# A change to a kernel

A Trainium2 kernel in Tile for eight cores. Each change is traced through the code before it is run; then its result is given, and at the end why.

## The kernel

This version passes the check below. Parts that the changes do not touch are left out, as marked.

~~~python
import contextlib
import numpy as np
import ml_dtypes
import concourse.bass as bass
from concourse import mybir
from concourse.dve_ops import TENSOR_TENSOR_REDUCE
from concourse.libnrt import CoreAddress, logical_to_physical_core_id
from concourse.replica_groups import get_dma_mask_from_physical
A = mybir.AluOpType
F = mybir.ActivationFunctionType
AX = mybir.AxisListType
f32 = mybir.dt.float32
f16 = mybir.dt.float16
bf16 = mybir.dt.bfloat16
GROUPS = [list(range(8))]
C8 = ("core_a", "core_b", "hbm")
def input_shard_spec():
    return {
        "x": (C8, None, None),
        "ctx_1024": (C8, None, None),
        "mask_Bx1x1xS2_ff0": (C8, None, None, None),
        "L1_ffn_gate_up_proj": (C8, None, None),
        "L1_ffn_down_proj": (C8, None, None),
    }
def _consts():
    p = np.arange(128)[:, None]
    c = np.arange(128)[None, :]
    ident = (p == c).astype(np.float32)
    kmask = 0.25 * (p // 16 == np.arange(8)[None, :])
    m2 = ((p >= 64) == (np.arange(32)[None, :] >= 16)).astype(np.float32)
    ind = np.zeros((128, 8, 128), np.float32)
    for j in range(8):
        ind[:, j, :] = -1.0 * ((p < 96) & (p % 32 == 1 + 2 * j + (c >= 64)))
    ones = np.ones((128, 128), np.float32)
    tri = (p < c).astype(np.float32)
    return np.concatenate([ident, kmask, m2, ind.reshape(128, -1), ones, tri], 1).astype(ml_dtypes.bfloat16)
def kernel(tc, ins, outs):
# ... lines 38 to 41 left out
    NCST = cst.shape[1]
    with tc.tile_pool(name="wp", bufs=1) as wp, tc.tile_pool(name="sp", bufs=1) as sp, \
            tc.tile_pool(name="tp", bufs=2) as tp, contextlib.ExitStack() as front:
        ps = front.enter_context(tc.tile_pool(name="ps", bufs=2, space=bass.MemoryType.PSUM))
        order = {}
        def seq(i):
            e = i.ins.engine
            if e in order:
                tc.add_manual_dep(i.ins, order[e].ins.name, mybir.DependencyInfo(mybir.DependencyClass.NoSync, mybir.DependencyReason.DATA))
            order[e] = i
            return i
        class InOrder:
            def __init__(self, eng):
                self.eng = eng
            def __getattr__(self, name):
                f = getattr(self.eng, name)
                return lambda *a, **k: seq(f(*a, **k))
        V, S, T, G = InOrder(nc.vector), InOrder(nc.scalar), InOrder(nc.tensor), InOrder(nc.gpsimd)
        def psS(dt=f32, n=1024):
            return ps.tile([128, n], dt, name="psS", tag="S", bufs=2)
        def psA(dt=f32, n=512):
            return ps.tile([128, n], dt, name="psA", tag="a", bufs=3)
        def psW(dt=f32, n=512):
            return ps.tile([128, n], dt, name="psW", tag="w", bufs=1)
        S.preload_act_table_set("natural_log_exp_and_others")
        xb = sp.tile([128, 4, 256], bf16, name="xb", tag="xh", bufs=3)
# ... lines 68 to 70 left out
        ck = sp.tile([128, 168], bf16, name="ck")
        nc.scalar.dma_start(out=ck[:], in_=cst[:, 0:168])
        cx = sp.tile([64, 256], bf16, name="cx")
        nc.sync.dma_start(out=cx[:], in_=ins["ctx_1024"].rearrange("b k d -> (b k) d"))
        wraw = [sp.tile([128, 4, 2, 256], bf16, name="wraw0", tag="wr0"), sp.tile([128, 6, 2, 256], bf16, name="wraw1", tag="wr1")]
        wtr = sp.tile([128, 4, 2, 256], bf16, name="wtr", tag="wtr")
        slots = {"L0_xattn_wk": (0, 0), "L0_xattn_wq": (0, 1), "L0_xattn_wv": (0, 2), "L0_xattn_wo": (0, 3), "L0_ffn_w_block": (1, 4),
                 "L1_xattn_Wk": (1, 0), "L1_xattn_Wq": (1, 1), "L1_xattn_Wv": (1, 2), "L1_xattn_Wo": (1, 3)}
        def load_w(name, eng):
            a, b = slots[name]
            t = wraw[a][:, b]
            eng.dma_start(out=t, in_=ins[name].rearrange("(a p) d -> p a d", p=128))
            return t
        def load_col(name, eng):
            t = wp.tile([128, 2], bf16, name="c_" + name)
            eng.dma_start(out=t[:], in_=ins[name].rearrange("(a p) -> p a", p=128))
            return t
        def load_row(name, eng):
            t = wp.tile([128, 256], bf16, name="r_" + name)
            eng.dma_start(out=t[:], in_=ins[name][:].unsqueeze(0).to_broadcast([128, 256]))
            return t
# ... lines 92 to 95 left out
        gur = sp.tile([128, 16, 256], bf16, name="gur", tag="pT", bufs=2)
# ... lines 97 to 99 left out
        wv0 = load_w("L0_xattn_wv", nc.sync)
        wo0 = load_w("L0_xattn_wo", nc.sync)
        ck2 = sp.tile([128, NCST - 168], bf16, name="ck2")
        nc.sync.dma_start(out=ck2[:], in_=cst[:, 168:NCST])
        mk = sp.tile([128, 64], bf16, name="mk")
# ... lines 105 to 107 left out
        xr = sp.tile([128, 4, 256], f32, name="xr0", tag="xf", bufs=5)
        x1 = sp.tile([128, 4, 256], f32, name="x1", tag="xf", bufs=5)
        dnr = sp.tile([128, 2, 1024], bf16, name="dnr", tag="xf", bufs=5)
        nc.sync.dma_start(out=dnr[:], in_=ins["L1_ffn_down_proj"].rearrange("e (a p) d -> p (e a) d", p=128))
        wr = load_row("L0_ffn_w_router", nc.sync)
        wk1 = load_w("L1_xattn_Wk", nc.sync)
        bk1 = load_col("L1_xattn_bk", nc.sync)
        wv1 = load_w("L1_xattn_Wv", nc.sync)
        wo1 = load_w("L1_xattn_Wo", nc.sync)
        bv1 = load_col("L1_xattn_bv", nc.sync)
        bo1 = load_row("L1_xattn_bo", nc.sync)
        gw = sp.tile([8, 256], bf16, name="gw")
        nc.sync.dma_start(out=gw[:], in_=ins["L1_ffn_gate_w"][:, :])
        wb = load_w("L0_ffn_w_block", nc.sync)
        wq1 = load_w("L1_xattn_Wq", nc.sync)
        bq1 = load_col("L1_xattn_bq", nc.sync)
        iota = sp.tile([128, 1024], f16, name="iota")
# ... lines 125 to 127 left out
        m2 = ck[:, 136:168]
        ind = ck2[:, 0:1024].rearrange("p (j c) -> p j c", j=8)
        ones = ck2[:, 1024:1152]
        tri = ck2[:, 1152:1280]
        eps = sp.tile([128, 1], f32, name="eps")
        V.memset(eps[:], 1e-5)
        msb = []
        for L in range(2):
            msb.append([])
            for h in range(2):
                t = sp.tile([128, 2, 128], bf16, name="ms%d%d" % (L, h))
                G.memset(t[:], 0.0)
                if L:
                    G.memset(t[:, :, 0:65:32], 1.0)
                msb[-1].append(t)
        ident16 = sp.tile([128, 128], f16, name="ident16")
        ident32 = sp.tile([128, 128], f32, name="ident32")
        m2f = sp.tile([128, 2], f32, name="m2f")
        G.tensor_copy(ident16[:], identb)
        G.tensor_copy(m2f[:], m2[:, 0:32:16])
        def cols_f32(b, name):
            t = sp.tile([128, 2], f32, name=name)
            G.tensor_copy(t[:], b[:])
            return t
        def evac(eng, dst, src):
            if eng is S:
                S.copy(dst, src)
            else:
                eng.tensor_copy(dst, src)
        def transpose_w(w, o, eng, pt):
            for k in range(2):
                for a in range(2):
                    T.transpose(pt[:, k * 256 + a * 128:k * 256 + (a + 1) * 128], w[:, a, k * 128:(k + 1) * 128], identb)
            evac(eng, o.rearrange("p a d -> p (a d)"), pt[:])
        def k_mm(wkT, pk):
            for hh in range(2):
                for k in range(2):
                    T.matmul(pk[:, hh * 64:hh * 64 + 64], lhsT=wkT[:, k, hh * 128:(hh + 1) * 128], rhs=cT[:, k, 0, :], start=(k == 0), stop=(k == 1))
        def spread(kbd, hh, kt, eng):
            eng.tensor_tensor(kbd[:, hh], kt[:].unsqueeze(1).to_broadcast([128, 8, 64]), kmask.unsqueeze(2).to_broadcast([128, 8, 64]), op=A.mult)
        def prep_v(L, wvT, pv):
            for k in range(2):
                T.matmul(pv[:, 0:256], lhsT=cT[:, k].rearrange("p r c -> p (r c)"), rhs=wvT[:, k, :], start=(k == 0), stop=(k == 1))
            vbd = wp.tile([128, 8, 34], f16, name="vbd%d" % L)
            G.tensor_copy(vbd[:, :, 32:34], m2[:, 0:32:16].unsqueeze(1).to_broadcast([128, 8, 2]))
            for i in range(2):
                S.activation(vbd[:, :, i * 16:(i + 1) * 16], pv[:, 0:256].rearrange("p (j c) -> p j c", j=8)[:, :, i * 16:(i + 1) * 16], F.Copy, scale=m2f[:, i:i + 1])
            return vbd
        def prep_b(L, woT, bv, bo, pb, eng):
            for k in range(2):
                T.matmul(pb[:, 0:256], lhsT=bv[:, k:k + 1].to_broadcast([128, 128]), rhs=woT[:, k, :], start=(k == 0), stop=False)
            T.matmul(pb[:, 0:256], lhsT=identb, rhs=bo[:], start=False, stop=True)
            bc = wp.tile([128, 256], f32, name="bc%d" % L)
            evac(eng, bc[:], pb[:, 0:256])
            return bc
        def stats(x, h, mv):
            sts = []
            for j in (2 * h, 2 * h + 1):
                sts.append(tp.tile([128, 6], f32, name="st", bufs=4))
                V.bn_stats(sts[-1][:], x[:, j, :])
            for i in range(2):
                V.bn_aggr(mv[:, 2 * h + i, :], sts[i][:])
        def rstd(mv, rs, a, b):
            S.activation(rs[:, a:b], mv[:, a:b, 1], F.Ln, bias=eps[:])
            S.activation(rs[:, a:b], rs[:, a:b], F.Exp, scale=-0.5)
        def nbias(mv, rs, nb, a, b):
            V.scalar_tensor_tensor(nb[:, a:b], mv[:, a:b, 0], -1.0, rs[:, a:b], A.mult, A.mult)
        def ln_tiles(name):
            return (sp.tile([128, 4, 2], f32, name="mv" + name), sp.tile([128, 4], f32, name="rs" + name),
                    sp.tile([128, 4], f32, name="nb" + name))
        def apply(o, x, rs, nb, j, eng):
            if eng is S:
                S.activation(o[:, j, :], x[:, j, :], F.Identity, bias=nb[:, j:j + 1], scale=rs[:, j:j + 1])
            else:
                eng.tensor_scalar(o[:, j, :], x[:, j, :], rs[:, j:j + 1], nb[:, j:j + 1], A.mult, A.add)
        def to_T(xn, o, h, eng):
            pt = psA(f16, 512)
            for k in range(2):
                for i in range(2):
                    T.transpose(pt[:, k * 256 + i * 128:k * 256 + (i + 1) * 128], xn[:, 2 * h + i, k * 128:(k + 1) * 128], ident16[:])
            evac(eng, o[:, :, h * 256:(h + 1) * 256], pt[:].rearrange("p (k c) -> p k c", k=2))
        def q_half(wqT, xT, qT, bqf, h):
            pq = (psA(), psW() if h else psA())
            for hh in range(2):
                for k in range(2):
                    T.matmul(pq[hh][:, 0:256], lhsT=wqT[:, k, hh * 128:(hh + 1) * 128], rhs=xT[:, k, h * 256:(h + 1) * 256], start=(k == 0), stop=(k == 1))
            S.activation(qT[:, 0, h * 256:(h + 1) * 256], pq[0][:, 0:256], F.Identity, bias=bqf[:, 0:1])
            V.tensor_scalar(qT[:, 1, h * 256:(h + 1) * 256], pq[1][:, 0:256], bqf[:, 1:2], None, A.add)
        def mask_mm(mrow):
            sc = psS()
            for hh in range(2):
                T.matmul(sc[:, hh * 512:(hh + 1) * 512], lhsT=ones, rhs=mrow, start=True, stop=False)
            return sc
        def score_mm(sc, qT, kbd, j, start):
            for hh in range(2):
                T.matmul(sc[:, hh * 512:(hh + 1) * 512], lhsT=qT[:, hh, j * 128:(j + 1) * 128], rhs=kbd[:, hh].rearrange("p h k -> p (h k)"), start=start, stop=True)
        def scores(qT, kbd, mrow, j):
            sc = psS() if mrow is None else mask_mm(mrow)
            score_mm(sc, qT, kbd, j, mrow is None)
            return sc
        def rowmax(o, sc):
            V.tensor_reduce(o, sc[:].rearrange("p (h k) -> p h k", h=16), axis=AX.X, op=A.max)
        def max_T(ms, mT, h, eng):
            pm = psA(bf16, 512)
            for i in range(2):
                T.transpose(pm[:, i * 128:(i + 1) * 128], ms[:, i, :], identb)
            evac(eng, mT[:, h * 256:(h + 1) * 256], pm[:, 0:256])
        def exps(kbd, qT, indL, mT, pT, h, hh):
            sT = psS()
            for i in range(4):
                o = sT[:, i * 256:(i + 1) * 256]
                T.matmul(o, lhsT=kbd[:, hh, 2 * i:2 * i + 2, :].rearrange("p h k -> p (h k)"), rhs=qT[:, hh, h * 256:(h + 1) * 256], start=True, stop=False)
                T.matmul(o, lhsT=indL[:, hh * 4 + i, :], rhs=mT[:, h * 256:(h + 1) * 256], start=False, stop=True)
            S.activation(pT[:, hh * 4:hh * 4 + 4, :].rearrange("p a c -> p (a c)"), sT[:], F.Exp)
        def pv_mm(pT, vbd, i):
            pc = psA()
            for jp in range(8):
                T.matmul(pc[:, jp * 34:(jp + 1) * 34], lhsT=pT[:, jp, i * 128:(i + 1) * 128], rhs=vbd[:, jp, :], start=True, stop=True)
            return pc[:, 0:272].rearrange("p (j c) -> p j c", j=8)
        def normalise(pcs, cn, h):
            rds = []
            for i in range(2):
                rds.append(tp.tile([128, 8, 2], f32, name="rdn"))
                V.reciprocal(rds[i][:], pcs[i][:, :, 32:34])
            for i in range(2):
                V.tensor_tensor(cn[:, 2 * h + i, :].rearrange("p (j s c) -> p j s c", j=8, s=2), pcs[i][:, :, 0:32].rearrange("p j (s c) -> p j s c", s=2), rds[i][:].unsqueeze(3).to_broadcast([128, 8, 2, 16]), op=A.mult)
        def o_mm(cT_, woT, h):
            po = psA()
            for i in range(2):
                for hh in range(2):
                    T.matmul(po[:, i * 256:(i + 1) * 256], lhsT=cT_[:, hh, (2 * h + i) * 128:(2 * h + i + 1) * 128], rhs=woT[:, hh, :], start=(hh == 0), stop=(hh == 1))
            return po
        def residual(xo, xres, po, h):
            V.tensor_tensor(xo[:, 2 * h:2 * h + 2, :].rearrange("p a d -> p (a d)"), po[:], xres[:, 2 * h:2 * h + 2, :].rearrange("p a d -> p (a d)"), op=A.add)
        mine = sp.tile([128, 4096], bf16, name="mine", tag="pT", bufs=2)
        mind = sp.tile([128, 2048], bf16, name="mind", tag="xf", bufs=5)
        every = sp.tile([128, 8, 4096], bf16, name="every", tag="every", bufs=1)
        everd = sp.tile([128, 8, 2048], bf16, name="everd")
        def expert_T(n):
            pt = psA(bf16, 1024)
            if n < 4:
                for k in range(2):
                    for i in range(4):
                        T.transpose(pt[:, k * 512 + i * 128:k * 512 + (i + 1) * 128], gur[:, 4 * n + i, k * 128:(k + 1) * 128], identb)
                S.copy(mine[:, n * 1024:(n + 1) * 1024], pt[:])
            else:
                n -= 4
                for q in (2 * n, 2 * n + 1):
                    for i in range(2):
                        for a in range(2):
                            c0 = (q % 2) * 512 + i * 256 + a * 128
                            T.transpose(pt[:, c0:c0 + 128], dnr[:, a, (q * 2 + i) * 128:(q * 2 + i + 1) * 128], identb)
                S.copy(mind[:, n * 1024:(n + 1) * 1024], pt[:])
        moe = contextlib.ExitStack()
        cc = moe.enter_context(tc.collective(replica_groups=GROUPS, shared_outs=[every[:], everd[:]], sems=3))
        def send(n, dst, src):
            inc = cc.remote_dma_broadcast_einops(dst, src, remote_sem=cc.sems[n], repeat="R p f -> S p R f")
            seq(cc.triggers[-1])
            return inc
        xn0 = sp.tile([128, 4, 256], f16, name="xn0", tag="xh", bufs=3)
        xT0 = sp.tile([128, 2, 512], f16, name="xT0", tag="xT", bufs=2)
# ... lines 289 to 293 left out
        pt = psA(bf16, 512)
        for k in range(2):
            T.transpose(pt[:, k * 128:k * 128 + 64], cx[:, k * 128:(k + 1) * 128], identb[0:64, 0:64])
        cT = sp.tile([128, 2, 2, 64], bf16, name="cT")
        nbias(mv, rs, nb, 0, 2)
        V.tensor_copy(cT[:], pt[:].rearrange("p (k c) -> p k c", k=4)[:, 0:2, 0:64].unsqueeze(2).to_broadcast([128, 2, 2, 64]))
        apply(xn0, xb, rs, nb, 0, V)
        apply(xn0, xb, rs, nb, 1, V)
        wk0T, wq0T, wv0T, wo0T = (wtr[:, i] for i in range(4))
        transpose_w(wk0, wk0T, S, psA(bf16, 512))
        transpose_w(wq0, wq0T, S, psW(bf16, 512))
        nbias(mv, rs, nb, 2, 4)
        pk = psA()
        k_mm(wk0T, pk)
        to_T(xn0, xT0, 0, S)
        apply(xn0, xb, rs, nb, 2, V)
        kbd0 = wp.tile([128, 2, 8, 64], f16, name="kbd0")
        kts = [sp.tile([128, 64], f32, name="kt%d" % i) for i in range(4)]
        for hh in (1, 0):
            V.tensor_scalar(kts[hh][:], pk[:, hh * 64:hh * 64 + 64], bk0[:, hh:hh + 1], None, A.add)
        spread(kbd0, 1, kts[1], G)
        bqf0 = cols_f32(bq0, "bqf0")
        apply(xn0, xb, rs, nb, 3, V)
        spread(kbd0, 0, kts[0], V)
        to_T(xn0, xT0, 1, V)
        qT0 = sp.tile([128, 2, 512], f16, name="qT0", tag="qT", bufs=1)
        q_half(wq0T, xT0, qT0, bqf0, 0)
        q_half(wq0T, xT0, qT0, bqf0, 1)
        sc = [scores(qT0, kbd0, None, 0), scores(qT0, kbd0, None, 1)]
        rowmax(msb[0][0][:, 0, 1:17], sc[0])
        rowmax(msb[0][0][:, 1, 1:17], sc[1])
        G.tensor_copy(ident32[:], identb)
        mf = sp.tile([128, 64], f32, name="mf")
        mh = sp.tile([128, 3, 64], bf16, name="mh")
        mr = sp.tile([128, 64], bf16, name="mr")
        ind1 = sp.tile([128, 8, 128], bf16, name="ind1")
        G.memset(mr[:], 0.0)
        G.tensor_scalar(mf[:], mk[:], -1e9, None, A.mult)
        G.tensor_copy(mh[:, 0, :], mf[:])
        G.tensor_tensor(mf[:], mf[:], mh[:, 0, :], op=A.subtract)
        G.tensor_copy(mh[:, 1, :], mf[:])
        G.tensor_tensor(mh[:, 2, :], mf[:], mh[:, 1, :], op=A.subtract)
        for r in range(3):
            G.tensor_copy(mr[32 * r:32 * r + 1, :], mh[32 * r:32 * r + 1, r, :])
        G.tensor_tensor(ind1[:].rearrange("p j (r k) -> p (j r) k", r=2), ind.rearrange("p j (r k) -> p (j r) k", r=2), mr[:].unsqueeze(1).to_broadcast([128, 16, 64]), op=A.add)
        expert_T(0)
        transpose_w(wv0, wv0T, S, psW(bf16, 512))
        sc.append(scores(qT0, kbd0, None, 2))
        rowmax(msb[0][1][:, 0, 1:17], sc[2])
        mT0 = sp.tile([128, 512], bf16, name="mT0", tag="mT")
        transpose_w(wo0, wo0T, S, psW(bf16, 512))
        max_T(msb[0][0], mT0, 0, S)
        expert_T(1)
        sc.append(scores(qT0, kbd0, None, 3))
        rowmax(msb[0][1][:, 1, 1:17], sc[3])
        vbd0 = prep_v(0, wv0T, psA())
        inc0 = send(0, every[:, :, 0:2048], mine[:, 0:2048])
        pT0 = [sp.tile([128, 8, 256], f16, name="pT0%d" % h, tag="pTh", bufs=2) for h in range(2)]
        exps(kbd0, qT0, ind, mT0, pT0[0], 0, 0)
        max_T(msb[0][1], mT0, 1, V)
        exps(kbd0, qT0, ind, mT0, pT0[0], 0, 1)
        bc0 = prep_b(0, wo0T, bv0, bo0, psA(), V)
        for j in range(4):
            G.tensor_tensor(xr[:, j, :], xb[:, j, :], bc0[:], op=A.add)
        kbd1 = wp.tile([128, 2, 8, 64], f16, name="kbd1")
        pk = psW()
        k_mm(wk1, pk)
        for hh in range(2):
            V.tensor_scalar(kts[2 + hh][:], pk[:, hh * 64:hh * 64 + 64], bk1[:, hh:hh + 1], None, A.add)
        exps(kbd0, qT0, ind, mT0, pT0[1], 1, 0)
        gst = sp.tile([8, 6], f32, name="gst")
        gmv = sp.tile([8, 2], f32, name="gmv")
        V.bn_stats(gst[:], gw[:])
        wst = sp.tile([128, 6], f32, name="wst")
        wmv = sp.tile([128, 2], f32, name="wmv")
        V.bn_stats(wst[:], wr[:])
        V.bn_aggr(gmv[:], gst[:])
        V.bn_aggr(wmv[:], wst[:])
        gwc = sp.tile([8, 256], f32, name="gwc")
        wrc = sp.tile([128, 256], f32, name="wrc")
        spread(kbd1, 0, kts[2], G)
        spread(kbd1, 1, kts[3], G)
        G.tensor_scalar(wrc[:], wr[:], wmv[:, 0:1], None, A.subtract)
        bqf1 = cols_f32(bq1, "bqf1")
        pcs = [pv_mm(pT0[0], vbd0, 0), pv_mm(pT0[0], vbd0, 1)]
        exps(kbd0, qT0, ind, mT0, pT0[1], 1, 1)
        V.tensor_scalar(gwc[:], gw[:], gmv[:, 0:1], None, A.subtract)
        gwT = sp.tile([128, 2, 16], f16, name="gwT")
        wgT = sp.tile([128, 2, 16], f16, name="wgT")
        gtmp = sp.tile([128, 2, 16], f32, name="gtmp")
        gt2 = sp.tile([128, 2, 16], f32, name="gt2")
        wo1T = wraw[1][:, 5]
        def gate_prep1():
            pg = psW()
            for k in range(2):
                T.transpose(pg[:, k * 8:k * 8 + 8], gwc[:, k * 128:(k + 1) * 128], ident32[0:8, 0:8])
            S.copy(gtmp[:, :, 0:8], pg[:, 0:16].rearrange("p (k c) -> p k c", k=2))
            G.tensor_copy(gwT[:, :, 0:8], gtmp[:, :, 0:8])
            G.tensor_tensor(gwT[:, :, 8:16], gtmp[:, :, 0:8], gwT[:, :, 0:8], op=A.subtract)
        def gate_prep2():
            pg = psW()
            for f in range(2):
                for k in range(2):
                    T.matmul(pg[:, f * 16:(f + 1) * 16], lhsT=wo1T[:, k, f * 128:(f + 1) * 128], rhs=gwT[:, k, :], start=(k == 0), stop=(k == 1))
            S.copy(gt2[:], pg[:, 0:32].rearrange("p (k c) -> p k c", k=2))
            G.tensor_tensor(gt2[:, :, 0:8], gt2[:, :, 0:8], gt2[:, :, 8:16], op=A.add)
            G.tensor_copy(wgT[:, :, 0:8], gt2[:, :, 0:8])
            G.tensor_tensor(wgT[:, :, 8:16], gt2[:, :, 0:8], wgT[:, :, 0:8], op=A.subtract)
        cn0 = sp.tile([128, 4, 256], f16, name="cn0", tag="xh", bufs=3)
        cTx0 = sp.tile([128, 2, 512], f16, name="cTx0", tag="cTx", bufs=1)
        normalise(pcs, cn0, 0)
        to_T(cn0, cTx0, 0, V)
        transpose_w(wo1, wo1T, S, psW(bf16, 512))
        expert_T(2)
        pcs = [pv_mm(pT0[1], vbd0, 0), pv_mm(pT0[1], vbd0, 1)]
        po0 = o_mm(cTx0, wo0T, 0)
        normalise(pcs, cn0, 1)
        gate_prep1()
        to_T(cn0, cTx0, 1, S)
        expert_T(3)
        residual(x1, xr, po0, 0)
        mv1, rs1, nb1 = ln_tiles("f")
        stats(x1, 0, mv1)
        rstd(mv1, rs1, 0, 2)
        po1 = o_mm(cTx0, wo0T, 1)
        inc1 = send(1, every[:, :, 2048:4096], mine[:, 2048:4096])
        raw = sp.tile([128, 4], f32, name="raw")
        def router(j):
            jk = tp.tile([128, 256], f32, name="jk", bufs=1)
            V.scalar_tensor_tensor(jk[:], x1[:, j, :], 1.0, wrc[:], A.mult, A.mult, accum_out=raw[:, j:j + 1])
        residual(x1, xr, po1, 1)
        xn1h = sp.tile([128, 4, 256], f16, name="xn1h", tag="xh", bufs=3)
        xT1 = sp.tile([128, 2, 512], f16, name="xT1", tag="xT", bufs=2)
        v1 = sp.tile([128, 4, 256], f32, name="v1", tag="xf", bufs=5)
        scr = sp.tile([128, 4], f32, name="scr")
        nscr = sp.tile([128, 4], f32, name="nscr")
        nbias(mv1, rs1, nb1, 0, 2)
        apply(xn1h, x1, rs1, nb1, 1, S)
        apply(xn1h, x1, rs1, nb1, 0, V)
        gate_prep2()
        stats(x1, 1, mv1)
        rstd(mv1, rs1, 2, 4)
        router(0)
        router(1)
        to_T(xn1h, xT1, 0, S)
        pbs = [psA(), psA()]
        def spread_scores(h):
            for p in pbs:
                for j in (2 * h, 2 * h + 1):
                    T.transpose(p[:, j * 128:(j + 1) * 128], scr[:, j:j + 1].to_broadcast([128, 128]), ident32[:])
        def block(h):
            ph = psS(f32, 512)
            for i in range(2):
                j = h * 2 + i
                for k in range(2):
                    T.matmul(ph[:, i * 256:(i + 1) * 256], lhsT=xT1[:, k, j * 128:(j + 1) * 128], rhs=wb[:, k, :], start=(k == 0), stop=(k == 1))
            return ph
        phs = [block(0)]
        nbias(mv1, rs1, nb1, 2, 4)
        apply(xn1h, x1, rs1, nb1, 3, S)
        S.preload_act_table_set("gelu_apprx_tanh_and_others")
        apply(xn1h, x1, rs1, nb1, 2, V)
        for j in (0, 1, 3, 2):
            G.tensor_tensor(v1[:, j, :], x1[:, j, :], xn1h[:, j, :], op=A.add)
        V.tensor_tensor(scr[:, 0:2], raw[:, 0:2], rs1[:, 0:2], op=A.mult)
        router(2)
        router(3)
        spread_scores(0)
        to_T(xn1h, xT1, 1, V)
        V.tensor_tensor(scr[:, 2:4], raw[:, 2:4], rs1[:, 2:4], op=A.mult)
        V.tensor_scalar(nscr[:], scr[:], -1.0, None, A.mult)
        spread_scores(1)
        phs.append(block(1))
        ges = [sp.tile([128, 2, 256], f32, name="ge%d" % h, tag="ge%d" % h) for h in range(2)]
        S.activation(ges[0][:].rearrange("p a d -> p (a d)"), phs[0][:], F.Gelu_apprx_tanh)
        rankv = sp.tile([128, 2], f32, name="rankv")
        ranks = sp.tile([128, 2], f32, name="ranks")
        sel = [sp.tile([128, 2], f32, name="sel%d" % h) for h in range(2)]
        for i in range(2):
            jk2 = sp.tile([128, 512], bf16, name="jk2%d" % i, tag="jk2")
            V.tensor_scalar(jk2[:], pbs[0][:], scr[:, i:i + 1], 0.0, A.is_gt, A.add, accum_out=rankv[:, i:i + 1])
        S.activation(ges[1][:].rearrange("p a d -> p (a d)"), phs[1][:], F.Gelu_apprx_tanh)
        for i in range(2):
            jk2 = sp.tile([128, 512], bf16, name="jk3%d" % i, tag="jk3")
            S.activation(jk2[:], pbs[1][:], F.Sign, bias=nscr[:, 2 + i:3 + i], accum_out=ranks[:, i:i + 1])
        S.preload_act_table_set("natural_log_exp_and_others")
        V.tensor_scalar(sel[0][:], rankv[:], 383.5, None, A.is_lt)
        bc1 = prep_b(1, wo1, bv1, bo1, psA(), S)
        x2 = sp.tile([128, 4, 256], f32, name="x2", tag="xf", bufs=5)
        mv2, rs2, nb2 = ln_tiles("a1")
        def merge(h):
            V.tensor_tensor(ges[h][:], ges[h][:], xn1h[:, 2 * h:2 * h + 2, :], op=A.subtract)
            if h:
                V.tensor_scalar(sel[1][:], ranks[:], 256.0, None, A.is_lt)
            for i in range(2):
                V.scalar_tensor_tensor(x2[:, 2 * h + i, :], ges[h][:, i, :], sel[h][:, i:i + 1], v1[:, 2 * h + i, :], A.mult, A.add)
        merge(0)
        stats(x2, 0, mv2)
        xr1 = sp.tile([128, 4, 256], f32, name="xr1", tag="xf", bufs=5)
        x3 = sp.tile([128, 4, 256], f32, name="x3", tag="xf", bufs=5)
        xn2 = sp.tile([128, 4, 256], f16, name="xn2", tag="xh", bufs=3)
        xT2 = sp.tile([128, 2, 512], f16, name="xT2", tag="xT", bufs=2)
        hl = sp.tile([128, 2, 4, 256], f16, name="hl", tag="pT", bufs=2)
        mrow = mr[:].unsqueeze(1).to_broadcast([128, 8, 64])
        def split_residual(j):
            G.tensor_tensor(xr1[:, j, :], x2[:, j, :], bc1[:], op=A.add)
            G.tensor_copy(hl[:, 0, j, :], xr1[:, j, :])
            G.tensor_tensor(hl[:, 1, j, :], xr1[:, j, :], hl[:, 0, j, :], op=A.subtract)
        rstd(mv2, rs2, 0, 2)
        merge(1)
        sc = [mask_mm(mrow), mask_mm(mrow)]
        nbias(mv2, rs2, nb2, 0, 2)
        apply(xn2, x2, rs2, nb2, 1, S)
        apply(xn2, x2, rs2, nb2, 0, V)
        stats(x2, 1, mv2)
        to_T(xn2, xT2, 0, S)
        rstd(mv2, rs2, 2, 4)
        qT1 = sp.tile([128, 2, 512], f16, name="qT1", tag="qT", bufs=1)
        nbias(mv2, rs2, nb2, 2, 4)
        apply(xn2, x2, rs2, nb2, 3, S)
        apply(xn2, x2, rs2, nb2, 2, V)
        q_half(wq1, xT2, qT1, bqf1, 0)
        score_mm(sc[0], qT1, kbd1, 0, False)
        score_mm(sc[1], qT1, kbd1, 1, False)
        to_T(xn2, xT2, 1, S)
        q_half(wq1, xT2, qT1, bqf1, 1)
        mx = [sp.tile([128, 2, 16], f32, name="mx%d" % h) for h in range(2)]
        r1 = [sp.tile([128, 2, 16], f32, name="r1%d" % h) for h in range(2)]
        def split_max(h):
            ms = msb[1][h]
            G.tensor_copy(ms[:, :, 1:17], mx[h][:])
            G.tensor_tensor(r1[h][:], mx[h][:], ms[:, :, 1:17], op=A.subtract)
            G.tensor_copy(ms[:, :, 33:49], r1[h][:])
            G.tensor_tensor(ms[:, :, 65:81], r1[h][:], ms[:, :, 33:49], op=A.subtract)
        for j in range(4):
            split_residual(j)
        rowmax(mx[0][:, 0, :], sc[0])
        rowmax(mx[0][:, 1, :], sc[1])
        split_max(0)
        xhl = [sp.tile([128, 2, 2, 256], f16, name="xhl%d" % h, tag="ge%d" % h) for h in range(2)]
        def residual_T(h, part, eng):
            pt = psW(f16, 512)
            for k in range(2):
                for i in range(2):
                    T.transpose(pt[:, k * 256 + i * 128:k * 256 + (i + 1) * 128], hl[:, part, 2 * h + i, k * 128:(k + 1) * 128], ident16[:])
            evac(eng, xhl[h][:, part].rearrange("p k c -> p (k c)"), pt[:])
        sc.append(scores(qT1, kbd1, mrow, 2))
        rowmax(mx[1][:, 0, :], sc[2])
        mT1 = sp.tile([128, 512], bf16, name="mT1", tag="mT")
        vbd1 = prep_v(1, wv1, psA())
        expert_T(4)
        sc.append(scores(qT1, kbd1, mrow, 3))
        residual_T(0, 0, S)
        max_T(msb[1][0], mT1, 0, S)
        expert_T(5)
        residual_T(0, 1, S)
        rowmax(mx[1][:, 1, :], sc[3])
        inc2 = send(2, everd[:], mind[:])
        split_max(1)
        pT1 = [sp.tile([128, 8, 256], f16, name="pT1%d" % h, tag="pTh", bufs=2) for h in range(2)]
        exps(kbd1, qT1, ind1, mT1, pT1[0], 0, 0)
        residual_T(1, 0, V)
        max_T(msb[1][1], mT1, 1, V)
        exps(kbd1, qT1, ind1, mT1, pT1[0], 0, 1)
        exps(kbd1, qT1, ind1, mT1, pT1[1], 1, 0)
        pcs = [pv_mm(pT1[0], vbd1, 0), pv_mm(pT1[0], vbd1, 1)]
        exps(kbd1, qT1, ind1, mT1, pT1[1], 1, 1)
        residual_T(1, 1, V)
        cn1 = sp.tile([128, 4, 256], f16, name="cn1", tag="xh", bufs=3)
        cTx1 = sp.tile([128, 2, 512], f16, name="cTx1", tag="cTx", bufs=1)
        lg = sp.tile([128, 4, 8], f32, name="lg")
        top = sp.tile([128, 4, 8], f32, name="top")
        def gate(h):
            pl = psW()
            for i in range(2):
                j = 2 * h + i
                mm = [(xhl[h][:, part, k, i * 128:(i + 1) * 128], gwT[:, k, :]) for part in range(2) for k in range(2)]
                mm += [(cTx1[:, hh, j * 128:(j + 1) * 128], wgT[:, hh, :]) for hh in range(2)]
                for n, (l, r) in enumerate(mm):
                    T.matmul(pl[:, i * 16:(i + 1) * 16], lhsT=l, rhs=r, start=(n == 0), stop=(n == len(mm) - 1))
            V.tensor_reduce(lg[:, 2 * h:2 * h + 2, :], pl[:, 0:32].rearrange("p (a s e) -> p a e s", a=2, s=2), axis=AX.X, op=A.add)
            for j in (2 * h, 2 * h + 1):
                V.max(top[:, j, :], lg[:, j, :])
        normalise(pcs, cn1, 0)
        to_T(cn1, cTx1, 0, V)
        pcs = [pv_mm(pT1[1], vbd1, 0), pv_mm(pT1[1], vbd1, 1)]
        po0 = o_mm(cTx1, wo1, 0)
        normalise(pcs, cn1, 1)
        gate(0)
        to_T(cn1, cTx1, 1, S)
        residual(x3, xr1, po0, 0)
        mv3, rs3, nb3 = ln_tiles("g")
        gate(1)
        sl = sp.tile([128, 4, 8], f32, name="sl")
        slb = sp.tile([128, 4, 8], bf16, name="slb")
        e1 = sp.tile([128, 4, 8], f32, name="e1")
        V.tensor_tensor(slb[:], lg[:], top[:, :, 1:2].to_broadcast([128, 4, 8]), op=A.is_ge)
        po1 = o_mm(cTx1, wo1, 1)
        pr = psA()
        for j in range(4):
# ... lines 594 to 600 left out
        ni = sp.tile([1, 8], mybir.dt.int32, name="ni")
        V.tensor_scalar(ni[:], pr[0:1, 32:40], 1.0, None, A.max)
        rl = sp.tile([128, 4, 8], f32, name="rl")
        V.scalar_tensor_tensor(rl[:], pr[:, 0:32].rearrange("p (j e) -> p j e", j=4), 1.0, sl[:], A.add, A.mult)
        cn8 = sp.tile([128, 8], f32, name="cn8")
# ... lines 606 to 609 left out
        xn3h = sp.tile([128, 4, 256], bf16, name="xn3h", tag="xh", bufs=3)
# ... lines 611 to 614 left out
        dd = sp.tile([128, 4], f32, name="dd")
# ... lines 616 to 620 left out
        ET = mybir.EngineType
        _, cnt = nc.values_load_multi_w_load_instructions(ni[0:1, 0:8], engines=[ET.PE, ET.DVE, ET.Activation], min_val=1, max_val=512, skip_runtime_bounds_check_because='counts are clamped when they are written')
# ... lines 623 to 628 left out
        w1 = sp.tile([128, 4], f32, name="w1")
        V, S, T, G = nc.vector, nc.scalar, nc.tensor, nc.gpsimd
        cc.wait_inc(cc.sems[0], inc0, acquire=[every[:, :, 0:2048]])
        cc.wait_inc(cc.sems[1], inc1, acquire=[every[:, :, 2048:4096]])
        cc.wait_inc(cc.sems[2], inc2, acquire=[everd[:]])
        moe.close()
        front.close()
        ps2 = front.enter_context(tc.tile_pool(name="ps2", bufs=2, space=bass.MemoryType.PSUM))
        def psY(dt=f32, n=512):
            return ps2.tile([128, n], dt, name="psY", tag="y", bufs=2)
        xg = [sp.tile([128, 2, 512], bf16, name="xg%d" % i, tag=t, bufs=1) for i, t in enumerate(("qT", "cTx"))]
        sgt = [sp.tile([128, 2, 512], bf16, name="sg%d" % i, tag="xT", bufs=2) for i in range(2)]
        actt = [sp.tile([128, 8, 512], bf16, name="act%d" % i, tag="pT", bufs=2) for i in range(2)]
        yl2 = sp.tile([128, 2, 2, 512], bf16, name="yl", tag="wtr")
        yl = [yl2[:, i] for i in range(2)]
        yT = sp.tile([128, 2, 1536], bf16, name="yT", tag="wr1")
        seq(G.memset(yl2[:], 0.0))
        P = [sp.tile([128, 4, 512], bf16, name="P%d" % i, tag="pTh", bufs=2) for i in range(2)]
        def onehot(e):
            for j in range(4):
                seq(V.tensor_scalar(P[e % 2][:, j, :].shape_from_register(sV[e]), iota[:, 0:512].shape_from_register(sV[e]), rl[:, j, e:e + 1], None, A.is_equal))
        def gather(e, eng):
            for k in range(2):
                px = psY()
                for j in range(4):
                    seq(T.matmul(px[:].shape_from_register(sT[e]), lhsT=xn3h[:, j, k * 128:(k + 1) * 128], rhs=P[e % 2][:, j, :].shape_from_register(sT[e]), start=(j == 0), stop=(j == 3)))
                o = xg[e % 2][:, k, :]
                if eng is S:
                    seq(S.activation(o.shape_from_register(s1[e]), px[:].shape_from_register(s1[e]), F.Copy))
                else:
                    seq(V.tensor_copy(o.shape_from_register(sV[e]), px[:].shape_from_register(sV[e])))
        def gate_up(e, it):
            sg = sgt[it // 2 % 2][:, it % 2, :]
            pg = ps2.tile([128, 2, 512], f32, name="psG", tag="gu", bufs=3)
            for half in range(2):
                for k in range(2):
                    c0 = (half * 2 + it // 4) * 1024 + k * 512 + it % 4 * 128
                    seq(T.matmul(pg[:, half, :].shape_from_register(sT[e]), lhsT=every[:, e, c0:c0 + 128], rhs=xg[e % 2][:, k, :].shape_from_register(sT[e]), start=(k == 0), stop=(k == 1)))
            seq(S.activation(sg.shape_from_register(s1[e]), pg[:, 0, :].shape_from_register(s1[e]), F.Silu))
            seq(V.custom_op(TENSOR_TENSOR_REDUCE, out=actt[e % 2][:, it, :].shape_from_register(sV[e]), in0=pg[:, 1, :].shape_from_register(sV[e]), in1=sg.shape_from_register(sV[e]), s1=1.0))
        def down(e):
            for k in range(2):
                py = psY()
                for it in range(8):
                    seq(T.matmul(py[:].shape_from_register(sT[e]), lhsT=everd[:, e, it * 256 + k * 128:it * 256 + (k + 1) * 128], rhs=actt[e % 2][:, it, :].shape_from_register(sT[e]), start=(it == 0), stop=(it == 7)))
                seq(S.activation(yl[e % 2][:, k, :].shape_from_register(s1[e]), py[:].shape_from_register(s1[e]), F.Copy))
        def pack(e):
            seq(V.tensor_copy(yT[:, :, bass.ds(offs[e], 512)], yl[e % 2]))
        o2 = sp.tile([128, 3, 8], f32, name="o2")
        off = o2[:, 1, :]
        def offsets():
            oi = sp.tile([1, 8], mybir.dt.int32, name="oi")
            seq(V.memset(o2[:, 0, 0:1], 0.0))
            seq(V.tensor_copy(o2[:, 0, 1:8], cn8[:, 0:7]))
            for i, d in enumerate((1, 2, 4)):
                a_, b_ = o2[:, i % 2, :], o2[:, (i + 1) % 2, :]
                seq(V.tensor_copy(b_[:, 0:d], a_[:, 0:d]))
                seq(V.tensor_tensor(b_[:, d:8], a_[:, d:8], a_[:, 0:8 - d], op=A.add))
            seq(V.tensor_scalar(oi[:], off[0:1, :], 1024.0, None, A.min))
            return nc.values_load_multi_w_load_instructions(oi[0:1, 0:8], engines=[ET.DVE], min_val=0, max_val=1024, skip_runtime_bounds_check_because='counts are clamped when they are written')[1]
        gk = sp.tile([128, 4, 8], f32, name="gk")
        g1 = sp.tile([128, 4, 8], f32, name="g1")
        gs = sp.tile([128, 2, 4], f32, name="gs")
        w2 = sp.tile([128, 4], f32, name="w2")
        def choices():
            seq(V.tensor_tensor(gk[:], rl[:], off.unsqueeze(1).to_broadcast([128, 4, 8]), op=A.add))
            seq(V.tensor_tensor(e1[:], lg[:], top[:, :, 0:1].to_broadcast([128, 4, 8]), op=A.is_ge))
            seq(V.tensor_tensor(g1[:], gk[:], e1[:], op=A.mult))
            seq(V.tensor_reduce(gs[:, 0, :], g1[:], axis=AX.X, op=A.add))
            seq(V.tensor_tensor(sl[:], sl[:], e1[:], op=A.subtract))
            seq(V.tensor_tensor(g1[:], gk[:], sl[:], op=A.mult))
            seq(V.tensor_reduce(gs[:, 1, :], g1[:], axis=AX.X, op=A.add))
            seq(S.activation(w2[:], dd[:], F.Tanh, scale=0.5))
            seq(V.tensor_scalar(w1[:], w2[:], -0.5, 0.5, A.mult, A.add))
            seq(V.tensor_scalar(w2[:], w2[:], 0.5, 0.5, A.mult, A.add))
        Pw = [sp.tile([128, 4, 512], f16, name="Pw%d" % i, tag="xf", bufs=5) for i in range(2)]
        PT = [sp.tile([128, 4, 512], f16, name="PT%d" % i, tag="xf", bufs=5) for i in range(2)]
        q1 = sp.tile([128, 512], f16, name="q1", tag="jk2")
        q2 = sp.tile([128, 512], f16, name="q2", tag="jk3")
        def combine_weights(i, j, eng):
            q = q1 if eng is V else q2
            w = Pw[i][:, j, :]
            io = iota[:, i * 512:(i + 1) * 512]
            return (lambda: seq(eng.tensor_scalar(q[:], io, gs[:, 0, j:j + 1], w1[:, j:j + 1], A.is_equal, A.mult)),
                    lambda: seq(eng.tensor_scalar(w, io, gs[:, 1, j:j + 1], w2[:, j:j + 1], A.is_equal, A.mult)),
                    lambda: seq(eng.tensor_tensor(w, q[:], w, op=A.add)))
        def combine_T(i, c):
            pt = psY(f16, 512)
            for j in range(4):
                seq(T.transpose(pt[:, j * 128:(j + 1) * 128], Pw[i][:, j, c * 128:(c + 1) * 128], ident16[:]))
            seq(S.copy(PT[i][:, c, :], pt[:]))
# ... lines 720 to 753 left out
        Y = sp.tile([128, 8, 256], bf16, name="Y", tag="wr0")
# ... lines 755 to 763 left out
        ob = sp.tile([128, 1024], bf16, name="ob", tag="xh", bufs=3)
        for j in range(4):
            po = ps2.tile([128, 2, 512], f32, name="psG", tag="gu", bufs=3)[:, 0, 0:256]
# ... lines 767 to 769 left out
        fin = sp.tile([128, 8, 4, 256], bf16, name="fin", tag="every", bufs=1)
        def peer(arm, r):
            node = arm.logical - arm.logical % 8
            return CoreAddress.from_physical(logical_to_physical_core_id(node + r, arm.node_id_4)), logical_to_physical_core_id(node + r, arm.node_id_4)
# ... lines 774 to 790 left out
~~~

## The check

Each version is built for the chip and then run in the instruction-level simulator with its race detector on. The run must end, and the outputs must be finite and agree with the reference within bounds. A version can fail by a data race, a semaphore race, a deadlock, NaN or inf, wrong values, a read of memory that it has not written, or a refusal by the build. The simulator fills memory that was never written with NaN and refuses most reads of bytes that still belong to an earlier tile. Tile gives a tile its slot at its first write; tiles of one tag take their slots in the order in which the code first writes them, while other ready work may be reordered; a deadlock over slots is found when the kernel is built. The race detector takes semaphore waits and drains, with what follows from them, as order. Queue order serves between TensorE's matmuls and transposes, except in the row-tile case below; on another engine it does not order a compute instruction's write after an earlier compute instruction's read, whatever the distance. It also counts as data races, when nothing orders them, two engines on one PSUM bank and 32-partition quadrant, reads included; two matmuls from different row tiles of one tiling mode into one bank and quadrant; and two Pool instructions in which different Q7 cores both read or both write the same 16 partitions, the cores being counted from each operand's start partition. A wait on an engine's compute instruction covers its earlier compute instructions. Most reads of SBUF or PSUM bytes last written under another tensor's name are refused, padding included.

## Change 1, to the kernel above

~~~diff
--- before.py
+++ after.py
@@ -165,13 +165,17 @@
                     T.matmul(pk[:, hh * 64:hh * 64 + 64], lhsT=wkT[:, k, hh * 128:(hh + 1) * 128], rhs=cT[:, k, 0, :], start=(k == 0), stop=(k == 1))
         def spread(kbd, hh, kt, eng):
             eng.tensor_tensor(kbd[:, hh], kt[:].unsqueeze(1).to_broadcast([128, 8, 64]), kmask.unsqueeze(2).to_broadcast([128, 8, 64]), op=A.mult)
-        def prep_v(L, wvT, pv):
+        def prep_v(L, wvT, pv, eng):
             for k in range(2):
                 T.matmul(pv[:, 0:256], lhsT=cT[:, k].rearrange("p r c -> p (r c)"), rhs=wvT[:, k, :], start=(k == 0), stop=(k == 1))
             vbd = wp.tile([128, 8, 34], f16, name="vbd%d" % L)
             G.tensor_copy(vbd[:, :, 32:34], m2[:, 0:32:16].unsqueeze(1).to_broadcast([128, 8, 2]))
             for i in range(2):
-                S.activation(vbd[:, :, i * 16:(i + 1) * 16], pv[:, 0:256].rearrange("p (j c) -> p j c", j=8)[:, :, i * 16:(i + 1) * 16], F.Copy, scale=m2f[:, i:i + 1])
+                o, src = vbd[:, :, i * 16:(i + 1) * 16], pv[:, 0:256].rearrange("p (j c) -> p j c", j=8)[:, :, i * 16:(i + 1) * 16]
+                if eng is S:
+                    S.activation(o, src, F.Copy, scale=m2f[:, i:i + 1])
+                else:
+                    eng.tensor_scalar(o, src, m2f[:, i:i + 1], None, A.mult)
             return vbd
         def prep_b(L, woT, bv, bo, pb, eng):
             for k in range(2):
@@ -206,13 +210,16 @@
                 for i in range(2):
                     T.transpose(pt[:, k * 256 + i * 128:k * 256 + (i + 1) * 128], xn[:, 2 * h + i, k * 128:(k + 1) * 128], ident16[:])
             evac(eng, o[:, :, h * 256:(h + 1) * 256], pt[:].rearrange("p (k c) -> p k c", k=2))
-        def q_half(wqT, xT, qT, bqf, h):
+        def q_half(wqT, xT, qT, bqf, h, eng=V):
             pq = (psA(), psW() if h else psA())
             for hh in range(2):
                 for k in range(2):
                     T.matmul(pq[hh][:, 0:256], lhsT=wqT[:, k, hh * 128:(hh + 1) * 128], rhs=xT[:, k, h * 256:(h + 1) * 256], start=(k == 0), stop=(k == 1))
             S.activation(qT[:, 0, h * 256:(h + 1) * 256], pq[0][:, 0:256], F.Identity, bias=bqf[:, 0:1])
-            V.tensor_scalar(qT[:, 1, h * 256:(h + 1) * 256], pq[1][:, 0:256], bqf[:, 1:2], None, A.add)
+            if eng is S:
+                S.activation(qT[:, 1, h * 256:(h + 1) * 256], pq[1][:, 0:256], F.Identity, bias=bqf[:, 1:2])
+            else:
+                V.tensor_scalar(qT[:, 1, h * 256:(h + 1) * 256], pq[1][:, 0:256], bqf[:, 1:2], None, A.add)
         def mask_mm(mrow):
             sc = psS()
             for hh in range(2):
@@ -227,6 +234,10 @@
             return sc
         def rowmax(o, sc):
             V.tensor_reduce(o, sc[:].rearrange("p (h k) -> p h k", h=16), axis=AX.X, op=A.max)
+        def warm(n):
+            pt = psW()
+            for _ in range(n):
+                T.matmul(pt[:], lhsT=ones, rhs=ck2[:, 0:512], start=True, stop=True)
         def max_T(ms, mT, h, eng):
             pm = psA(bf16, 512)
             for i in range(2):
@@ -336,17 +347,17 @@
         for r in range(3):
             G.tensor_copy(mr[32 * r:32 * r + 1, :], mh[32 * r:32 * r + 1, r, :])
         G.tensor_tensor(ind1[:].rearrange("p j (r k) -> p (j r) k", r=2), ind.rearrange("p j (r k) -> p (j r) k", r=2), mr[:].unsqueeze(1).to_broadcast([128, 16, 64]), op=A.add)
+        transpose_w(wv0, wv0T, S, psW(bf16, 512))
         expert_T(0)
-        transpose_w(wv0, wv0T, S, psW(bf16, 512))
         sc.append(scores(qT0, kbd0, None, 2))
         rowmax(msb[0][1][:, 0, 1:17], sc[2])
         mT0 = sp.tile([128, 512], bf16, name="mT0", tag="mT")
         transpose_w(wo0, wo0T, S, psW(bf16, 512))
+        sc.append(scores(qT0, kbd0, None, 3))
         max_T(msb[0][0], mT0, 0, S)
         expert_T(1)
-        sc.append(scores(qT0, kbd0, None, 3))
         rowmax(msb[0][1][:, 1, 1:17], sc[3])
-        vbd0 = prep_v(0, wv0T, psA())
+        vbd0 = prep_v(0, wv0T, psA(), V)
         inc0 = send(0, every[:, :, 0:2048], mine[:, 0:2048])
         pT0 = [sp.tile([128, 8, 256], f16, name="pT0%d" % h, tag="pTh", bufs=2) for h in range(2)]
         exps(kbd0, qT0, ind, mT0, pT0[0], 0, 0)
@@ -355,11 +366,6 @@
         bc0 = prep_b(0, wo0T, bv0, bo0, psA(), V)
         for j in range(4):
             G.tensor_tensor(xr[:, j, :], xb[:, j, :], bc0[:], op=A.add)
-        kbd1 = wp.tile([128, 2, 8, 64], f16, name="kbd1")
-        pk = psW()
-        k_mm(wk1, pk)
-        for hh in range(2):
-            V.tensor_scalar(kts[2 + hh][:], pk[:, hh * 64:hh * 64 + 64], bk1[:, hh:hh + 1], None, A.add)
         exps(kbd0, qT0, ind, mT0, pT0[1], 1, 0)
         gst = sp.tile([8, 6], f32, name="gst")
         gmv = sp.tile([8, 2], f32, name="gmv")
@@ -371,8 +377,6 @@
         V.bn_aggr(wmv[:], wst[:])
         gwc = sp.tile([8, 256], f32, name="gwc")
         wrc = sp.tile([128, 256], f32, name="wrc")
-        spread(kbd1, 0, kts[2], G)
-        spread(kbd1, 1, kts[3], G)
         G.tensor_scalar(wrc[:], wr[:], wmv[:, 0:1], None, A.subtract)
         bqf1 = cols_f32(bq1, "bqf1")
         pcs = [pv_mm(pT0[0], vbd0, 0), pv_mm(pT0[0], vbd0, 1)]
@@ -403,17 +407,22 @@
         cTx0 = sp.tile([128, 2, 512], f16, name="cTx0", tag="cTx", bufs=1)
         normalise(pcs, cn0, 0)
         to_T(cn0, cTx0, 0, V)
-        transpose_w(wo1, wo1T, S, psW(bf16, 512))
         expert_T(2)
         pcs = [pv_mm(pT0[1], vbd0, 0), pv_mm(pT0[1], vbd0, 1)]
         po0 = o_mm(cTx0, wo0T, 0)
         normalise(pcs, cn0, 1)
+        transpose_w(wo1, wo1T, S, psW(bf16, 512))
         gate_prep1()
         to_T(cn0, cTx0, 1, S)
+        kbd1 = wp.tile([128, 2, 8, 64], f16, name="kbd1")
+        pk = psW()
+        k_mm(wk1, pk)
         expert_T(3)
         residual(x1, xr, po0, 0)
         mv1, rs1, nb1 = ln_tiles("f")
         stats(x1, 0, mv1)
+        for hh in range(2):
+            V.tensor_scalar(kts[2 + hh][:], pk[:, hh * 64:hh * 64 + 64], bk1[:, hh:hh + 1], None, A.add)
         rstd(mv1, rs1, 0, 2)
         po1 = o_mm(cTx0, wo0T, 1)
         inc1 = send(1, every[:, :, 2048:4096], mine[:, 2048:4096])
@@ -421,6 +430,8 @@
         def router(j):
             jk = tp.tile([128, 256], f32, name="jk", bufs=1)
             V.scalar_tensor_tensor(jk[:], x1[:, j, :], 1.0, wrc[:], A.mult, A.mult, accum_out=raw[:, j:j + 1])
+        router(0)
+        router(1)
         residual(x1, xr, po1, 1)
         xn1h = sp.tile([128, 4, 256], f16, name="xn1h", tag="xh", bufs=3)
         xT1 = sp.tile([128, 2, 512], f16, name="xT1", tag="xT", bufs=2)
@@ -431,15 +442,15 @@
         apply(xn1h, x1, rs1, nb1, 1, S)
         apply(xn1h, x1, rs1, nb1, 0, V)
         gate_prep2()
+        warm(2)
         stats(x1, 1, mv1)
+        to_T(xn1h, xT1, 0, S)
         rstd(mv1, rs1, 2, 4)
-        router(0)
-        router(1)
-        to_T(xn1h, xT1, 0, S)
+        S.preload_act_table_set("gelu_apprx_tanh_and_others")
         pbs = [psA(), psA()]
-        def spread_scores(h):
+        def spread_scores():
             for p in pbs:
-                for j in (2 * h, 2 * h + 1):
+                for j in range(4):
                     T.transpose(p[:, j * 128:(j + 1) * 128], scr[:, j:j + 1].to_broadcast([128, 128]), ident32[:])
         def block(h):
             ph = psS(f32, 512)
@@ -448,46 +459,46 @@
                 for k in range(2):
                     T.matmul(ph[:, i * 256:(i + 1) * 256], lhsT=xT1[:, k, j * 128:(j + 1) * 128], rhs=wb[:, k, :], start=(k == 0), stop=(k == 1))
             return ph
+        warm(1)
         phs = [block(0)]
         nbias(mv1, rs1, nb1, 2, 4)
-        apply(xn1h, x1, rs1, nb1, 3, S)
-        S.preload_act_table_set("gelu_apprx_tanh_and_others")
         apply(xn1h, x1, rs1, nb1, 2, V)
-        for j in (0, 1, 3, 2):
+        apply(xn1h, x1, rs1, nb1, 3, V)
+        for j in (0, 1, 2, 3):
             G.tensor_tensor(v1[:, j, :], x1[:, j, :], xn1h[:, j, :], op=A.add)
-        V.tensor_tensor(scr[:, 0:2], raw[:, 0:2], rs1[:, 0:2], op=A.mult)
-        router(2)
-        router(3)
-        spread_scores(0)
-        to_T(xn1h, xT1, 1, V)
-        V.tensor_tensor(scr[:, 2:4], raw[:, 2:4], rs1[:, 2:4], op=A.mult)
-        V.tensor_scalar(nscr[:], scr[:], -1.0, None, A.mult)
-        spread_scores(1)
-        phs.append(block(1))
         ges = [sp.tile([128, 2, 256], f32, name="ge%d" % h, tag="ge%d" % h) for h in range(2)]
         S.activation(ges[0][:].rearrange("p a d -> p (a d)"), phs[0][:], F.Gelu_apprx_tanh)
+        router(2)
+        to_T(xn1h, xT1, 1, V)
+        router(3)
+        V.tensor_tensor(scr[:], raw[:], rs1[:], op=A.mult)
+        V.tensor_scalar(nscr[:], scr[:], -1.0, None, A.mult)
+        phs.append(block(1))
+        S.activation(ges[1][:].rearrange("p a d -> p (a d)"), phs[1][:], F.Gelu_apprx_tanh)
+        spread_scores()
+        bc1 = prep_b(1, wo1, bv1, bo1, psA(), S)
+        S.preload_act_table_set("natural_log_exp_and_others")
+        V.tensor_tensor(ges[0][:], ges[0][:], xn1h[:, 0:2, :], op=A.subtract)
+        for j in range(2):
+            G.tensor_tensor(ges[1][:, j, :], ges[1][:, j, :], xn1h[:, 2 + j, :], op=A.subtract)
+        spread(kbd1, 0, kts[2], G)
+        spread(kbd1, 1, kts[3], G)
         rankv = sp.tile([128, 2], f32, name="rankv")
         ranks = sp.tile([128, 2], f32, name="ranks")
         sel = [sp.tile([128, 2], f32, name="sel%d" % h) for h in range(2)]
         for i in range(2):
             jk2 = sp.tile([128, 512], bf16, name="jk2%d" % i, tag="jk2")
             V.tensor_scalar(jk2[:], pbs[0][:], scr[:, i:i + 1], 0.0, A.is_gt, A.add, accum_out=rankv[:, i:i + 1])
-        S.activation(ges[1][:].rearrange("p a d -> p (a d)"), phs[1][:], F.Gelu_apprx_tanh)
         for i in range(2):
             jk2 = sp.tile([128, 512], bf16, name="jk3%d" % i, tag="jk3")
             S.activation(jk2[:], pbs[1][:], F.Sign, bias=nscr[:, 2 + i:3 + i], accum_out=ranks[:, i:i + 1])
-        S.preload_act_table_set("natural_log_exp_and_others")
         V.tensor_scalar(sel[0][:], rankv[:], 383.5, None, A.is_lt)
-        bc1 = prep_b(1, wo1, bv1, bo1, psA(), S)
         x2 = sp.tile([128, 4, 256], f32, name="x2", tag="xf", bufs=5)
         mv2, rs2, nb2 = ln_tiles("a1")
-        def merge(h):
-            V.tensor_tensor(ges[h][:], ges[h][:], xn1h[:, 2 * h:2 * h + 2, :], op=A.subtract)
-            if h:
-                V.tensor_scalar(sel[1][:], ranks[:], 256.0, None, A.is_lt)
-            for i in range(2):
-                V.scalar_tensor_tensor(x2[:, 2 * h + i, :], ges[h][:, i, :], sel[h][:, i:i + 1], v1[:, 2 * h + i, :], A.mult, A.add)
+        def merge(j):
+            V.scalar_tensor_tensor(x2[:, j, :], ges[j // 2][:, j % 2, :], sel[j // 2][:, j % 2:j % 2 + 1], v1[:, j, :], A.mult, A.add)
         merge(0)
+        merge(1)
         stats(x2, 0, mv2)
         xr1 = sp.tile([128, 4, 256], f32, name="xr1", tag="xf", bufs=5)
         x3 = sp.tile([128, 4, 256], f32, name="x3", tag="xf", bufs=5)
@@ -500,23 +511,27 @@
             G.tensor_copy(hl[:, 0, j, :], xr1[:, j, :])
             G.tensor_tensor(hl[:, 1, j, :], xr1[:, j, :], hl[:, 0, j, :], op=A.subtract)
         rstd(mv2, rs2, 0, 2)
-        merge(1)
+        V.tensor_scalar(sel[1][:], ranks[:], 256.0, None, A.is_lt)
+        merge(2)
         sc = [mask_mm(mrow), mask_mm(mrow)]
+        warm(6)
         nbias(mv2, rs2, nb2, 0, 2)
         apply(xn2, x2, rs2, nb2, 1, S)
         apply(xn2, x2, rs2, nb2, 0, V)
+        merge(3)
         stats(x2, 1, mv2)
         to_T(xn2, xT2, 0, S)
         rstd(mv2, rs2, 2, 4)
+        warm(2)
         qT1 = sp.tile([128, 2, 512], f16, name="qT1", tag="qT", bufs=1)
         nbias(mv2, rs2, nb2, 2, 4)
         apply(xn2, x2, rs2, nb2, 3, S)
         apply(xn2, x2, rs2, nb2, 2, V)
         q_half(wq1, xT2, qT1, bqf1, 0)
+        to_T(xn2, xT2, 1, V)
         score_mm(sc[0], qT1, kbd1, 0, False)
         score_mm(sc[1], qT1, kbd1, 1, False)
-        to_T(xn2, xT2, 1, S)
-        q_half(wq1, xT2, qT1, bqf1, 1)
+        q_half(wq1, xT2, qT1, bqf1, 1, S)
         mx = [sp.tile([128, 2, 16], f32, name="mx%d" % h) for h in range(2)]
         r1 = [sp.tile([128, 2, 16], f32, name="r1%d" % h) for h in range(2)]
         def split_max(h):
@@ -537,18 +552,18 @@
                 for i in range(2):
                     T.transpose(pt[:, k * 256 + i * 128:k * 256 + (i + 1) * 128], hl[:, part, 2 * h + i, k * 128:(k + 1) * 128], ident16[:])
             evac(eng, xhl[h][:, part].rearrange("p k c -> p (k c)"), pt[:])
+        expert_T(4)
+        expert_T(5)
+        inc2 = send(2, everd[:], mind[:])
         sc.append(scores(qT1, kbd1, mrow, 2))
         rowmax(mx[1][:, 0, :], sc[2])
         mT1 = sp.tile([128, 512], bf16, name="mT1", tag="mT")
-        vbd1 = prep_v(1, wv1, psA())
-        expert_T(4)
+        vbd1 = prep_v(1, wv1, psA(), S)
+        residual_T(0, 0, S)
         sc.append(scores(qT1, kbd1, mrow, 3))
-        residual_T(0, 0, S)
         max_T(msb[1][0], mT1, 0, S)
-        expert_T(5)
         residual_T(0, 1, S)
         rowmax(mx[1][:, 1, :], sc[3])
-        inc2 = send(2, everd[:], mind[:])
         split_max(1)
         pT1 = [sp.tile([128, 8, 256], f16, name="pT1%d" % h, tag="pTh", bufs=2) for h in range(2)]
         exps(kbd1, qT1, ind1, mT1, pT1[0], 0, 0)
~~~

### Trace

**Step 1. Hunks in order.**
- `prep_v` takes `eng`. The scaled evacuation of `pv` (tag `a`) is ScalarE `Copy` or VectorE `tensor_scalar`.
- `q_half` takes `eng=V`. The second evacuation may be on ScalarE.
- `warm(n)`: n matmuls into one `psW` tile, never read.
- Early section: `transpose_w(wv0)` goes before `expert_T(0)`, `scores(...,3)` before `max_T(...0)`, and `prep_v(0)` to V.
- `kbd1`, `pk`, `k_mm`, the `kts[2:4]` adds and the two spreads leave their old places.
- `transpose_w(wo1)` is later. `k_mm(wk1)` follows `to_T(cn0,...,1)`, and the `kts` adds follow `stats(x1,0)`.
- `router(0)` and `router(1)` are earlier. `warm(2)`, `warm(1)` and the gelu table load move in. `spread_scores` becomes one call, and `apply` of j=3 goes to V.
- Gelu, `prep_b(1)`, the table load, the subtractions (V and G) and the `kbd1` spreads are reordered. `merge` is per j.
- `warm(6)`, `warm(2)`, `to_T(xn2,...,1,V)` and `q_half(...,1,S)` are set.
- `expert_T(4)`, `expert_T(5)` and `send(2)` precede `scores(...,2)`.

**Step 2. PSUM budget and names.** Tag S is 2 slots of 2 banks, `a` is 3 banks and `w` is 1, so 8 banks, unchanged. `warm` asks `psW()` for 512 fp32, which is one bank. `ck2` is 1448-168=1280 columns wide. `ones` is 1024:1152 and the rhs is 0:512, both written by the `ck2` DMA and both bf16. One matmul fills 2 KiB with `start=True`, which is legal. `eng is S` compares wrapper objects. `V` and `S` are rebound to `nc.vector` and `nc.scalar` only after the last `prep_v` and `q_half` calls, so the branches select correctly.

**Step 3. New operands.** V `tensor_scalar(o, src, m2f[:, i:i+1], None, A.mult)` has one PSUM tensor input, an fp32 [128,1] pointer and fp16 SBUF output. The Trainium skill's PSUM page allows VectorE one PSUM tensor input. `m2f` comes from G, long before. `vbd0` columns 32:34 come from G and 0:32 from V, so all 34 are written. G `tensor_tensor(ges[1][:, j, :], ..., xn1h..., subtract)` is all SBUF, fp32 with fp16, the operand kinds of the `v1` add. No GpSimd operand lies in PSUM.

**Step 4. Early tag S.** Does `scores(3)` ahead of `max_T(0)` block? `sc[0]` and `sc[1]` fill both slots. `sc[2]` takes the one freed by `rowmax(...sc[0])`, and `sc[3]` the one freed by `rowmax(...sc[1])`, both earlier in V's order. The first `exps` needs `rowmax(sc[2])`, also earlier. `max_T(0)` reads `msb[0][0]`, filled by the first two rowmaxes. Nothing circular.

**Step 5. Early tags `a` and `w`.** `expert_T(0)`, `max_T`, `expert_T(1)` and `prep_v` rotate over three banks. The fourth needs `expert_T(0)`'s `S.copy`, earlier on S. Tag `w` runs wv0, wo0, and now wo1 directly, each evacuated by S before the next first write. V evacuates `pv` after `rowmax(sc[3])`, whose matmuls precede `pv`'s on TensorE.

**Step 6. Middle, tag `w`.** The order is wo1 transpose, `gate_prep1`, `pk`, `gate_prep2`, `warm(2)`, `warm(1)`. `pk` waits for `S.copy(gtmp...)`. `gate_prep2` writes only after the two `V.tensor_scalar(kts[2 + hh]...)`. Those sit behind `residual(x1, xr, po0, 0)` and `stats(x1,0)`, which need `po0`, issued on TensorE before `pk`. Could the V adds wait for something TensorE does after `gate_prep2`? They precede `residual(...po1,1)` on V, so they do not. `gate_prep2` reads `wo1T`, whose S evacuation came before `gate_prep1`'s.

**Step 7. Middle, tag `a`.** `to_T(cn0,0)` is third beside the two `pcs`. `expert_T(2)`, two new `pcs` and `po0` follow. Each needs a bank freed by `normalise`, by `to_T`'s V copy or by S copies, all earlier in their queues. Then come `to_T(cn0,1)`, `expert_T(3)` and `po1`, which find `pcs` freed by `normalise(pcs, cn0, 1)` and one bank freed by S. Closed by those reads.

**Step 8. Routers moved.** `router(0)` reads `x1[:,0]`, written by `residual(...,0)`. `wrc` is written on G before gate work and before `send(1)`'s trigger. `jk` with `bufs=1` is reused by V, with Tile's wait. `raw` columns 0 to 3 are all written before `V.tensor_tensor(scr[:], raw[:], rs1[:])`, and `rs1` is complete after `rstd(...,2,4)`. `nscr` follows. Values match the old split form.

**Step 9. Block section, loop of slots.** First writes in tag `a` run `to_T(xn1h,0)`, `to_T(xn1h,1)`, `pbs[0]`, `pbs[1]`, then `pb`. A tile takes its slot at first write, so declaring `pbs` early holds nothing. At `pb`, the two `pbs` are live and the third bank is free after `to_T`'s V copy. V's copy precedes `router(3)` and `scr`, while `spread_scores` waits for `scr`; TensorE issued the transposes and `block(1)` first. S runs Gelu 0, Gelu 1, then the `bc1` copy. Gelu 1 needs `block(1)`, which needs that V copy, which needs nothing from S past `to_T(0)` and `rstd`. Order is consistent.

**Step 10. Unread `warm` tiles.** Does a never-read tile block the single `w` bank? Its accessors are only its matmuls, and a release depends on accessors alone. The next writer is TensorE again, and the check accepts queue order there. All use full row tiles. `warm(2)` waits for `S.copy(gt2...)` as reader of the preceding tile. No reader shares the bank during a write. `warm(6)` and `warm(2)` precede `q_half(...,1)`'s `psW`, again TensorE after TensorE.

**Step 11. Activation tables.** Ln and Exp of `rstd(mv1,...,2,4)` precede the gelu load. Only the Gelus and the `bc1` copy follow. `Sign` now runs after `natural_log_exp_and_others`. The skill's ScalarE page counts cheap functions as filler in every set, though its list does not name sign, and says the back end places needed loads. A small doubt remains.

**Step 12. Merges.** `merge(0)` and `merge(1)` use `ges[0]` (V subtraction) and `sel[0]`. `merge(2)` follows `sel[1]` and reads G's subtraction of `ges[1][:,0]`; `merge(3)` precedes `stats(x2, 1, mv2)`. Every column of `x2` is written before its statistics. `kbd1` is spread on G before the `score_mm` calls, from `kts[2:4]` written in step 6. G needs only Gelu 1 before that.

**Step 13. Layer 1 queries.** `q_half(0)` takes two `a` banks and `to_T(xn2,1,V)` the third, freed by S's copy of `to_T(xn2,0)`. V evacuates the query first and then the transpose, matching TensorE order. `q_half(1,S)` needs one `a` bank, freed by S or V earlier, then `psW`, freed after `warm`. Both halves of `qT1` are written. Bias `bqf1[:,1:2]` is fp32 from G.

**Step 14. Experts 4 and 5.** `mind` shares tag `xf` with five slots. Up to `x3`, first writes stay `dnr`, `xr`, `x1`, `v1`, `x2`, `xr1`, `mind`, `x3`. `xr1` can take `xr`'s slot and `mind` `x1`'s; the readers of both are issued earlier. `send(2)` follows both S copies into `mind`, so all 2048 columns exist. Its trigger precedes `split_max(1)`, as before. The G copy inside `prep_v(1)` now follows it, and neither expert transpose needs that. `scores(2)` and `(3)` wait for rowmaxes already issued. The semaphore order 0, 1, 2 and the waits are unchanged.

**Step 15. Numbers.** `apply` of j=3 on V rather than S shifts only rounding before an fp16 store. The router scores do not read `xn1h`, so ranks hold. A close top-2 gate could in principle move.

**Weighing.** No fault was found. The riskiest new access is `warm`'s write to the only `w` bank after `gate_prep2`, closed by `S.copy(gt2[:], pg[:, 0:32]...)` earlier in S's order and by TensorE queue order afterwards. The forecast is a pass, with slot ordering as the leading residual risk.

Verdict before the run: it passes the check (chance of passing: 89 in 100).

### Result

The version passed the check.

## Why change 1 passed

A near version deadlocked:

~~~text
concourse.bass_interp.DeadlockException: Deadlock detected!
Tile psW_559 (needed by I-560, InstMatmult from kernel.py::58) is waiting for a slot of tag 'w' of pool 'ps' (bufs=1); all of that tag's slots are held by psW_512.
If the tiles on a line above must be live at the same time, raise bufs= for their tag or give some of them another tag.
Core 0, ins I-561, InstMatmult from kernel.py::58 deadlocked waiting for instruction I-560, InstMatmult from kernel.py::58 to start in instruction I-561
Core 0, ins I-562, InstMatmult from kernel.py::58 deadlocked waiting for instruction I-561, InstMatmult from kernel.py::58 to start in instruction I-562
[cut]
~~~

From that version to this one:

~~~diff
--- before.py
+++ after.py
@@ -422,4 +422,6 @@
         mv1, rs1, nb1 = ln_tiles("f")
         stats(x1, 0, mv1)
+        for hh in range(2):
+            V.tensor_scalar(kts[2 + hh][:], pk[:, hh * 64:hh * 64 + 64], bk1[:, hh:hh + 1], None, A.add)
         rstd(mv1, rs1, 0, 2)
         po1 = o_mm(cTx0, wo0T, 1)
@@ -463,6 +465,4 @@
         apply(xn1h, x1, rs1, nb1, 2, V)
         apply(xn1h, x1, rs1, nb1, 3, V)
-        for hh in range(2):
-            V.tensor_scalar(kts[2 + hh][:], pk[:, hh * 64:hh * 64 + 64], bk1[:, hh:hh + 1], None, A.add)
         for j in (0, 1, 2, 3):
             G.tensor_tensor(v1[:, j, :], x1[:, j, :], xn1h[:, j, :], op=A.add)
~~~

The place most easily broken is the single bank of tag `w`. `pk = psW()` with `k_mm(wk1, pk)` fills it, and the next `w` tile is `pg` in `gate_prep2`. By the slot rule, that first write waits until the two `V.tensor_scalar(kts[2 + hh][:], ...)` have read `pk`.

Here those adds follow `stats(x1, 0, mv1)` on VectorE, so they need only `po0`'s residual, `pk` and earlier work. TensorE issued the matmuls of both before `gate_prep2`, and the slot comes free.

The near version put them after `nbias(mv1, rs1, nb1, 2, 4)` and the two applies. That `nbias` needs `rstd(mv1, rs1, 2, 4)` on ScalarE. In ScalarE's enforced order it stands behind `S.copy(gt2[:], ...)` and the copy of `to_T(xn1h, xT1, 0, S)`, both of which need TensorE to run `gate_prep2` and beyond. TensorE in turn waits for `pk`'s bank, which closes the circle.

The message says `psW_559` waits on tag `w` (`bufs=1`) held by `psW_512`. It prints only generated names. The holder is `pk`, since moving just its two readers removes the deadlock, and the waiting tile is `gate_prep2`'s `pg`, the next first write in that tag. The slot rule comes from the check's text and the message, and the chain from the code.

The trace in hindsight. The forecast was right. Step 6 decided it: it names the order `gate_prep1`, `pk`, `gate_prep2`, asks whether the VectorE adds could wait for later TensorE work, and closes that with their place on VectorE, behind `stats(x1,0)` and before `residual(...po1,1)`. That is exactly the line on which the near version differs. The weighing ranked the unread `warm` tile as riskiest, although `pk` held across `gate_prep2` was the tighter point. The pass shows that neither step 11's doubt about `Sign` nor step 15's doubt about a moved gate choice made the check fail for the tested inputs; on a chip both are not run.

To carry over. When a PSUM tile is moved in a tag with `bufs=1` and queues are kept in program order, check that its readers' queue needs nothing that is issued behind the tag's next first write, following the other engines' order as well.
